# A change to a kernel

A Trainium2 kernel in raw Bass. Each change is traced through the code before it is run; then its result is given, and at the end why.

## The inputs

From the reference program:

~~~python
kernel_name = 'mk_xattn_ffn_d4_seqx_r8_367e93'
~~~

The reference program's inputs, by name, type and shape:

~~~text
x: float32 [4, 512, 128]
ctx_1024: float32 [4, 77, 128]
mask_BxS2_bf1: bool [4, 77]
mask_Bx1xSxS2_fk1: float32 [4, 1, 512, 77]
mask_BxS2_bk0: bool [4, 77]
L0_xattn_Wq: float32 [128, 128]
L0_xattn_bq: float32 [128]
L0_xattn_Wk: float32 [128, 128]
L0_xattn_bk: float32 [128]
L0_xattn_Wv: float32 [128, 128]
L0_xattn_bv: float32 [128]
L0_xattn_Wo: float32 [128, 128]
L0_xattn_bo: float32 [128]
L0_ffn_Wg: float32 [128, 8]
L0_ffn_gamma: float32 [8, 128]
L0_ffn_beta: float32 [8, 128]
L0_ffn_W1: float32 [8, 128, 512]
L0_ffn_b1: float32 [8, 512]
L0_ffn_W2: float32 [8, 512, 128]
L0_ffn_b2: float32 [8, 128]
L1_xattn_ln_x_g: float32 [128]
L1_xattn_ln_x_b: float32 [128]
L1_xattn_ln_l_g: float32 [128]
L1_xattn_ln_l_b: float32 [128]
L1_xattn_qn_g: float32 [64]
L1_xattn_kn_g: float32 [64]
L1_xattn_Wq: float32 [128, 1024]
L1_xattn_Wkv: float32 [128, 2048]
L1_xattn_Wout: float32 [1024, 128]
L1_xattn_bout: float32 [128]
L1_ffn_router_w: float32 [8, 128]
L1_ffn_actor_w1: float32 [50, 128]
L1_ffn_actor_b1: float32 [50]
L1_ffn_actor_w2: float32 [6, 50]
L1_ffn_actor_b2: float32 [6]
L1_ffn_gate_w: float32 [8, 336, 128]
L1_ffn_up_w: float32 [8, 336, 128]
L1_ffn_down_w: float32 [8, 128, 336]
L2_xattn_wq: float32 [128, 128]
L2_xattn_bq: float32 [128]
L2_xattn_wk: float32 [128, 128]
L2_xattn_bk: float32 [128]
L2_xattn_wv: float32 [128, 128]
L2_xattn_bv: float32 [128]
L2_xattn_wo: float32 [128, 128]
L2_xattn_bo: float32 [128]
L2_ffn_P_w: float32 [64, 128]
L2_ffn_U1: float32 [12, 64]
L2_ffn_U2: float32 [12, 64]
L2_ffn_U3: float32 [12, 64]
L2_ffn_W1: float32 [12, 512, 128]
L2_ffn_W2: float32 [12, 128, 512]
L2_ffn_b2: float32 [12, 128]
L3_xattn_ln_gamma: float32 [128]
L3_xattn_ln_beta: float32 [128]
L3_xattn_Wq: float32 [128, 512]
L3_xattn_Wkv: float32 [128, 1024]
L3_xattn_Wout: float32 [512, 128]
L3_ffn_router_w: float32 [128, 8]
L3_ffn_router_b: float32 [8]
L3_ffn_sw1: float32 [128, 256]
L3_ffn_sb1: float32 [256]
L3_ffn_sw2: float32 [256, 128]
L3_ffn_sb2: float32 [128]
L3_ffn_rw1: float32 [8, 128, 256]
L3_ffn_rb1: float32 [8, 256]
L3_ffn_rw2: float32 [8, 256, 128]
L3_ffn_rb2: float32 [8, 128]
~~~

## The kernel

This version passes the check below. Parts that the changes do not touch are left out, as marked.

~~~python
from contextlib import ExitStack
import concourse.bass as bass
from concourse import mybir
F32 = mybir.dt.float32
U8 = mybir.dt.uint8
U32 = mybir.dt.uint32
ALU = mybir.AluOpType
ACT = mybir.ActivationFunctionType
AX = mybir.AxisListType
P = 128
BATCH, SEQ, KEYS = 4, 512, 77
TILES = BATCH * SEQ // P
# ... lines 13 to 21 left out
class Core:
    def __init__(self, nc, ctx, dram, layers):
        self.nc, self.ctx, self.dram, self.layers = nc, ctx, dram, layers
        self.ps = ctx.enter_context(nc.psum_tensor("banks", [P, 8, 512], F32))
# ... lines 26 to 34 left out
    def sb(self, ctx, name, shape, dt=F32):
# ... lines 36 to 89 left out
class Norm:
    def __init__(self, c, ctx, tag, inner_eps=None, gain=None, shift=None, banks=0):
        self.c, self.inner_eps, self.gain, self.shift = c, inner_eps, gain, shift
        self.banks = c.ps[:, banks:banks + HALVES, :]
# ... lines 94 to 107 left out
    def vector(self, dve):
# ... lines 109 to 124 left out
        if self.inner_eps is not None:
            step(dve.tensor_tensor(half, self.var[:], self.rstd[:], ALU.mult))
            step(dve.tensor_tensor(half, half, self.rstd[:], ALU.mult))
            dve.tensor_scalar(spread, half, self.inner_eps, None, ALU.add).then_inc(self.var_ready, 1)
# ... lines 129 to 131 left out
        scale = self.rstd if self.inner_eps is None else self.scale
# ... lines 133 to 140 left out
    def tensor(self, pe):
        for b in range(BATCH):
# ... lines 143 to 145 left out
            for t in range(TPB):
                last = pe.transpose(self.banks[:, b % HALVES, t * P:(t + 1) * P], self.stage[:, b % HALVES, t, :], self.c.ident[:])
            last.then_inc(self.turned, 1)
    def scalar(self, act):
        act.wait_ge(self.var_ready, 1)
        act.activation(self.std[:], self.work[:, 1, :], ACT.Sqrt).then_inc(self.std_ready, 1)
        if self.inner_eps is not None:
            act.wait_ge(self.var_ready, 2)
            act.activation(self.std2[:], self.work[:, 2, :], ACT.Sqrt).then_inc(self.std_ready, 1)
        scale = self.rstd if self.inner_eps is None else self.scale
        act.wait_ge(self.scaled, 1)
        for b in range(BATCH):
# ... lines 158 to 164 left out
            if self.gain is None:
                ins = act.activation(out, self.banks[:, b % HALVES, :], ACT.Copy)
            else:
                ins = act.activation(out, self.banks[:, b % HALVES, :], ACT.Identity, bias=self.shift, scale=self.gain)
            ins.then_inc(self.ready, 1)
    def wait(self, eng, b=BATCH - 1):
        eng.wait_ge(self.ready, b + 1)
def cross_attention(c, tag, H, D, score_scale, mask, **norm_args):
    nc, ps = c.nc, c.ps
    FB = H * D // P
# ... lines 175 to 180 left out
    with ExitStack() as ctx:
# ... lines 182 to 195 left out
        norm = Norm(c, ctx, tag, banks=3 if FB == 1 else 2, **norm_args)
# ... lines 197 to 217 left out
        with nc.Block() as block:
# ... lines 219 to 225 left out
            def _(pool):
# ... lines 227 to 234 left out
                if biased:
                    norm.wait(pool)
# ... lines 237 to 261 left out
            def _(pe):
# ... lines 263 to 271 left out
                norm.tensor(pe)
# ... lines 273 to 340 left out
                norm.wait(pe, 0)
# ... lines 342 to 345 left out
                norm.wait(pe)
# ... lines 347 to 354 left out
            def _(act):
# ... lines 356 to 362 left out
                norm.scalar(act)
# ... lines 364 to 402 left out
            def _(dve):
# ... lines 404 to 420 left out
                norm.vector(dve)
# ... lines 422 to 456 left out
                dve.engine_nop().then_inc(y_added, 1)
# ... lines 458 to 513 left out
class TopTwo:
    E, FIRST = 8, 0
    def __init__(self, c, ctx, norm):
        self.c, self.norm = c, norm
# ... lines 518 to 534 left out
    def vector(self, dve):
        c, norm, step = self.c, self.norm, InOrder(dve, self.order)
        dve.wait_ge(self.scored, 1)
        step(dve.tensor_tensor(self.rows[:], c.ps[:, 7, 0:TILES * self.E].rearrange("p (n e) -> p n e", n=TILES),
                               bcast(norm.std2[:], [None, self.E]), ALU.mult))
# ... lines 540 to 543 left out
        step(dve.tensor_tensor(self.total[:], self.total[:], norm.rstd[:], ALU.mult))
        for n in range(TILES):
            last = dve.tensor_scalar(self.own[:, n, :], c.resid[:, n, :], norm.mean[:, n:n + 1], self.total[:, n:n + 1], ALU.subtract, ALU.mult)
        step(last)
        step(dve.tensor_tensor(c.resid[:], c.resid[:], self.own[:], ALU.add))
class Sampled:
    E, FIRST = 8, 0
    HID, KMAX = 50, 6
    def __init__(self, c, ctx, norm):
# ... lines 553 to 559 left out
        self.keep = c.sb(ctx, "L1f_keep", [P, TILES, self.E])
        self.weight = c.sb(ctx, "L1f_weight", [P, TILES, self.E])
        self.top = TopK(c, ctx, "L1f", self.E, self.E)
        self.pick = TopK(c, ctx, "L1f_pick", 8, 1)
        self.soft = Softmax(c, ctx, "L1f", self.E)
        self.w_in, self.scored, self.order = c.sem("L1f_wr_in"), c.sem("L1f_scored"), c.sem("L1f_route_order")
        self.hid_done, self.hid_ready = c.sem("L1f_actor_done"), c.sem("L1f_actor_ready")
    def sync(self, sp):
        for sb, name in ((self.wr, "L1f_wr"), (self.a1, "L1f_a1"), (self.a2, "L1f_a2")):
            sp.dma_start(sb[:], self.c.dram[name]).then_inc(self.w_in, 16)
    def tensor(self, pe):
        c = self.c
        pe.wait_ge(self.w_in, 48)
        for n in range(TILES):
            last = pe.matmul(c.ps[:, 7, n * self.E:(n + 1) * self.E], c.normT[:, n * P:(n + 1) * P], self.wr[:], start=True, stop=True)
        last.then_inc(self.scored, 1)
        for b in range(BATCH):
            pe.matmul(c.ps[0:self.HID, b, :], self.a1[:], c.normT[:, b * SEQ:(b + 1) * SEQ], start=True, stop=True).then_inc(self.hid_done, 1)
        pe.wait_ge(self.hid_ready, BATCH)
        for n in range(TILES):
            last = pe.matmul(c.ps[:, 6, n * 8:n * 8 + self.KMAX], self.hid[:, n * P:(n + 1) * P], self.a2[:], start=True, stop=True)
        last.then_inc(self.scored, 1)
    def scalar(self, act):
        for b in range(BATCH):
            act.wait_ge(self.hid_done, b + 1)
            act.activation(self.hid[:, b * SEQ:(b + 1) * SEQ], self.c.ps[0:self.HID, b, :], ACT.Gelu_apprx_tanh,
                           bias=self.c.vec("L1f_b1")[0:self.HID]).then_inc(self.hid_ready, 1)
        self.soft.scalar(act)
    def vector(self, dve):
        c, step = self.c, InOrder(dve, self.order)
        step(dve.memset(self.choice[:], -1e30))
        dve.wait_ge(self.scored, 1)
        step(dve.tensor_copy(self.rows[:], c.ps[:, 7, 0:TILES * self.E].rearrange("p (n e) -> p n e", n=TILES)))
        self.soft.vector(dve, step, self.rows[:])
        self.top.find(dve, step, self.soft.exps)
        dve.wait_ge(self.scored, 2)
        logits = self.choice[:, :, 0:self.KMAX]
        step(dve.tensor_tensor(logits, c.ps[:, 6, 0:TILES * 8].rearrange("p (n k) -> p n k", n=TILES)[:, :, 0:self.KMAX],
                               bcast(c.row("L1f_b2")[:, 0:self.KMAX], [TILES, None]), ALU.add))
        step(dve.tensor_scalar(logits, logits, -30.0, 30.0, ALU.max, ALU.min))
        self.pick.find(dve, step, self.choice)
        step(dve.tensor_tensor(self.keep[:], bcast(c.count12[:, 0:self.E], [TILES, None]),
                               bcast(self.pick.placef[:, :, 0], [None, self.E]), ALU.is_le))
        step(dve.tensor_tensor(self.keep[:], self.keep[:], self.top.top[:], ALU.mult))
        self.top.spread(dve, step, self.keep[:], self.weight[:])
class TopProbs:
    E, FIRST = 9, 1
    def __init__(self, c, ctx, norm):
        self.c = c
        self.wr = c.sb(ctx, "L3f_wr", [P, 8])
        self.rows = c.sb(ctx, "L3f_rows", [P, TILES, 8])
        self.weight = c.sb(ctx, "L3f_weight", [P, TILES, 9])
        self.top = TopK(c, ctx, "L3f", 8, 2)
        self.soft = Softmax(c, ctx, "L3f", 8)
        self.w_in, self.scored, self.order = c.sem("L3f_wr_in"), c.sem("L3f_scored"), c.sem("L3f_route_order")
    def sync(self, sp):
        sp.dma_start(self.wr[:], self.c.dram["L3f_wr"]).then_inc(self.w_in, 16)
    def tensor(self, pe):
        pe.wait_ge(self.w_in, 16)
        for n in range(TILES):
            last = pe.matmul(self.c.ps[:, 7, n * 8:(n + 1) * 8], self.c.normT[:, n * P:(n + 1) * P], self.wr[:], start=True, stop=True)
        last.then_inc(self.scored, 1)
    def scalar(self, act):
        self.soft.scalar(act)
    def vector(self, dve):
        c, step = self.c, InOrder(dve, self.order)
        step(dve.memset(self.weight[:], 1.0))
        dve.wait_ge(self.scored, 1)
        step(dve.tensor_tensor(self.rows[:], c.ps[:, 7, 0:TILES * 8].rearrange("p (n e) -> p n e", n=TILES),
                               bcast(c.row("L3f_rb")[:, 0:8], [TILES, None]), ALU.add))
        self.soft.vector(dve, step, self.rows[:])
        self.top.find(dve, step, self.soft.exps)
        self.top.spread(dve, step, self.top.top[:, :, 0:2], self.weight[:, :, 1:9])
def experts(c, tag, router_kind, kind, R, F, inner_eps=None):
    nc, ps = c.nc, c.ps
    gated, folded = kind == "swiglu", kind == "relu"
    W1 = 2 * R * F if gated else R * F
    GAIN, SHIFT = W1 + F, W1 + F + 1
    PACKED = {"relu": SHIFT + 1, "gelu": W1 + F, "swiglu": W1}[kind]
    SLOTS = F if gated else 4
    YBANK = 6 if gated else 4
    func = {"relu": ACT.Relu, "gelu": ACT.Gelu, "swiglu": ACT.Silu}[kind]
    with ExitStack() as ctx:
        norm = Norm(c, ctx, tag, inner_eps)
        route = router_kind(c, ctx, norm)
        E = route.E
        PAIRS = E // HALVES
        tail_expert = E % HALVES
        w1 = c.sb(ctx, f"{tag}_w1", [P, HALVES, PACKED])
        w2 = c.sb(ctx, f"{tag}_w2", [R, HALVES, F, P])
        hid = c.sb(ctx, f"{tag}_hidden", [R, HALVES, F, SEQ])
        w1g = c.sb(ctx, f"{tag}_w1g", [P, HALVES, W1]) if folded else w1
        b1 = c.sb(ctx, f"{tag}_b1", [P, HALVES, F]) if folded else None
        gate = c.sb(ctx, f"{tag}_gate", [R, F, SEQ]) if gated else None
        w_in = c.pair(f"{tag}_w_in")
        hid_done, gate_ready, hid_ready = (c.sem(f"{tag}_{n}") for n in ("hid_done", "gate_ready", "hid_ready"))
        out_done, out_added = c.sem(f"{tag}_out_done"), c.pair(f"{tag}_out_added")
        scaled, shift_done, shift_ready = c.sem(f"{tag}_scaled"), c.sem(f"{tag}_shift_done"), c.sem(f"{tag}_shift_ready")
        if not gated:
            b2 = c.sb(ctx, f"{tag}_b2", [E, P])
            weightT = c.sb(ctx, f"{tag}_weightT", [E, SEQ])
            b2_in, wT_done, wT_ready, b2_done, b2_added = (c.sem(f"{tag}_{n}") for n in ("b2_in", "wT_done", "wT_ready", "b2_done", "b2_added"))
        routed = c.sem(f"{tag}_routed")
        MM = 2 if gated else 1
        def steps(eng, make, use, bias=lambda i: None):
            def run(q, us, after, bias=lambda i: None):
                at = [(q, u, b) for u in us for b in range(BATCH)]
                for i, (now, then) in enumerate(zip(at, at[1:] + [after])):
                    if then is not None:
                        make(*then)
                    use(*now)
                    bias(i)
            with eng.Fori(0, PAIRS - 1) as q:
                run(q, range(HALVES), (q + 1, 0, 0))
            run(PAIRS - 1, range(HALVES), (PAIRS, 0, 0) if tail_expert else None, bias)
            if tail_expert:
                run(PAIRS, range(1), None)
        with nc.Block() as block:
            @block.sync
            def _(sp):
                def load(e, u):
                    sp.dma_start(w1[:, u, :], c.dram[f"{tag}_{'gu' if gated else 'w1'}"][bass.ds(e, 1)].rearrange(
                        "e d g f -> (e d) (g f)" if gated else "e d f -> (e d) f")).then_inc(w_in[u], 16)
                    sp.dma_start(w2[:, u], c.dram[f"{tag}_{'dn' if gated else 'w2'}"][bass.ds(e, 1)].rearrange(
                        "e r f d -> (e r) f d")).then_inc(w_in[u], 16)
                route.sync(sp)
                if not gated:
                    sp.dma_start(b2[:], c.dram[f"{tag}_b2"]).then_inc(b2_in, 16)
                for u in range(HALVES):
                    load(u, u)
                with sp.Fori(1, PAIRS) as q:
                    for u in range(HALVES):
                        sp.wait_ge(out_done, (q * HALVES + u - 1) * BATCH)
                        load(q * HALVES + u, u)
                if tail_expert:
                    sp.wait_ge(out_done, (E - 2) * BATCH)
                    load(E - 1, 0)
            if folded:
                @block.gpsimd
                def _(pool):
                    with pool.Fori(0, PAIRS) as q:
                        for u in range(HALVES):
                            pool.wait_ge(w_in[u], q * 32 + 32)
                            pool.tensor_tensor(w1g[:, u, :], w1[:, u, 0:W1], w1[:, u, GAIN:GAIN + 1].broadcast_to([P, W1]), ALU.mult).then_inc(scaled, 1)
# ... lines 704 to 710 stand in the diff
                    if b == 0:
                        pe.wait_ge(w_in[u], q * 32 + 32)
                        if folded:
                            pe.wait_ge(scaled, e + 1)
                            if not isinstance(e, int) or e > 0:
                                pe.wait_ge(shift_ready, e)
                            for f in range(F):
                                last = pe.matmul(ps[:, 6, f:f + 1], w1[:, u, f * R:(f + 1) * R],
                                                 w1[:, u, SHIFT:SHIFT + 1], start=True, stop=True)
                            last.then_inc(shift_done, 1)
                    if not isinstance(s, int) or s > 0:
                        pe.wait_ge(hid_ready, s * F)
                    for f in range(F):
                        slot = (b * F + f) % SLOTS
                        for m in range(MM):
                            pe.matmul(ps[0:R, m * SLOTS + slot, :], w1g[:, u, (m * F + f) * R:(m * F + f + 1) * R],
                                      c.normT[:, b * SEQ:(b + 1) * SEQ], start=True, stop=True).then_inc(hid_done, 1)
                def result(q, u, b):
                    s = (q * HALVES + u) * BATCH + b
                    pe.wait_ge(hid_ready, s * F + F)
                    pe.wait_ge(out_added[b % 2], (q * HALVES + u) * (BATCH // 2) + b // 2 + 1)
                    for t in range(TPB):
                        for f in range(F):
                            last = pe.matmul(ps[:, YBANK + b % 2, t * P:(t + 1) * P], hid[:, b % 2, f, t * P:(t + 1) * P],
                                             w2[:, u, f, :], start=(f == 0), stop=(f == F - 1))
                    last.then_inc(out_done, 1)
                def bias(i):
                    b = i // 2
                    if i == 0:
                        pe.wait_ge(b2_in, 16)
                        pe.wait_ge(routed, 1)
                    if i % 2 == 0:
                        if b > 0:
                            pe.wait_ge(b2_added, b)
                        for t in range(TPB):
                            last = pe.transpose(ps[0:E, 7, t * P:(t + 1) * P], route.weight[:, b * TPB + t, :], c.ident[:])
                        last.then_inc(wT_done, 1)
                    else:
                        pe.wait_ge(wT_ready, b + 1)
# ... lines 750 to 756 stand in the diff
                if gated:
                    steps(pe, hidden, result)
                else:
                    steps(pe, hidden, result, bias)
            @block.scalar
            def _(act):
                norm.scalar(act)
                def activate(q, u, b):
                    e = q * HALVES + u
                    s = e * BATCH + b
                    if folded and b == 0:
                        act.wait_ge(shift_ready, e + 1)
                    for f in range(F):
                        slot = (b * F + f) % SLOTS
                        act.wait_ge(hid_done, (s * F + f) * MM + 1)
                        if gated:
                            act.activation(gate[:, f, :], ps[0:R, slot, :], func).then_inc(gate_ready, 1)
                        else:
                            bias = b1[:, u, f:f + 1] if folded else w1[:, u, W1 + f:W1 + f + 1]
                            act.activation(hid[:, b % 2, f, :], ps[0:R, slot, :], func, bias=bias).then_inc(hid_ready, 1)
                def bias(i):
                    if i % 2 == 0:
                        act.wait_ge(wT_done, i // 2 + 1)
                        act.activation(weightT[:], ps[0:E, 7, :], ACT.Copy).then_inc(wT_ready, 1)
                activate(0, 0, 0)
                route.scalar(act)
                if gated:
                    steps(act, activate, lambda q, u, b: None)
                else:
                    steps(act, activate, lambda q, u, b: None, bias)
            @block.vector
            def _(dve):
                norm.vector(dve)
                flat = route.weight[:].rearrange("p n e -> p (n e)")
                def add(q, u, b):
                    e = q * HALVES + u
                    s = e * BATCH + b
                    dve.wait_ge(out_done, s + 1)
                    dve.wait_ge(out_added[b % 2], e * (BATCH // 2) + b // 2 + 1)
                    if biased[0]:
                        dve.wait_ge(b2_added, biased[0])
                    for t in range(TPB):
                        n = b * TPB + t
                        last = dve.scalar_tensor_tensor(out=c.resid[:, n, :], in0=ps[:, YBANK + b % 2, t * P:(t + 1) * P],
                                                        scalar=flat[:, bass.ds(n * E + e, 1)], in1=c.resid[:, n, :],
                                                        op0=ALU.mult, op1=ALU.add)
                    last.then_inc(out_added[b % 2], 1)
                def finish_hidden(q, u, b):
                    e = q * HALVES + u
                    s = e * BATCH + b
                    if folded and b == 0:
                        dve.wait_ge(shift_done, e + 1)
                        dve.tensor_tensor(b1[:, u, :], ps[:, 6, 0:F], w1[:, u, W1:W1 + F], ALU.add).then_inc(shift_ready, 1)
                    for f in range(F if gated else 0):
                        dve.wait_ge(gate_ready, s * F + f + 1)
                        dve.wait_ge(hid_done, (s * F + f) * MM + 2)
                        dve.tensor_tensor(hid[:, b % 2, f, :], gate[:, f, :], ps[0:R, SLOTS + f, :], ALU.mult).then_inc(hid_ready, 1)
                biased = [0]
                def bias(i):
                    if i % 2 == 1:
                        b = i // 2
                        x = c.resid[:, b * TPB:(b + 1) * TPB, :]
                        dve.wait_ge(b2_done, b + 1)
# ... lines 820 to 830 stand in the diff
                    steps(dve, finish_hidden, add, bias)
                for h in range(2):
                    dve.wait_ge(out_added[h], E * 2 + 1)
                if not gated:
                    dve.wait_ge(b2_added, BATCH)
def latent_attention(c):
    nc, ps = c.nc, c.ps
    PAIRS, D = 8, 64
    NK = SEQ + KEYS
    KB = 5
    BK = (NK + KB - 1) // KB
    STEPS = 2 * TPB
    TURNS = PAIRS * BATCH
    RING = 4
    AHEAD = 3
    Q, V4, NORMS, Y, V1, KL, KC, NKL = range(STEPS)
    FOR = {Q: 1, V4: 1, NORMS: 1, Y: -1, V1: 1, KL: 2, KC: 2, NKL: 2}
    PROLOGUE = [(KL, 0), (KC, 0), (NKL, 0), (Q, 0), (V4, 0), (NORMS, 0), (V1, 0), (KL, 1), (KC, 1), (NKL, 1)]
    with ExitStack() as ctx:
        norm = Norm(c, ctx, "L1", inner_eps=1e-5, gain=c.vec("L1_lg"), shift=c.vec("L1_lb"))
        keysT = c.sb(ctx, "L1_keysT", [P, BATCH, KB * BK])
        w_all = c.sb(ctx, "L1_w_all", [P, PAIRS + 1, 3, P])
        wq, wk = c.sb(ctx, "L1_wq", [P, P]), c.sb(ctx, "L1_wk", [P, P])
        wo = c.sb(ctx, "L1_wo", [P, PAIRS + 1, P])
        keep, barred = c.sb(ctx, "L1_keep", [P, BATCH, KEYS], U8), c.sb(ctx, "L1_barred", [P, BATCH, KEYS])
        cx, cstage = c.sb(ctx, "L1_cx", [KEYS, BATCH, P]), c.sb(ctx, "L1_cstage", [KEYS, BATCH, P])
        cstats, cwork = c.sb(ctx, "L1_cstats", [KEYS, BATCH, 6]), c.sb(ctx, "L1_cwork", [KEYS, 6, BATCH])
        gains = c.sb(ctx, "L1_gains", [P, 1])
        q2, kT = c.sb(ctx, "L1_q2", [P, 2, 2, SEQ]), c.sb(ctx, "L1_kT", [P, 2, NK])
        v, qinv = c.sb(ctx, "L1_v", [BK, 2, KB, P]), c.sb(ctx, "L1_qinv", [P, 2, STEPS])
        ksq, qsq = c.sb(ctx, "L1_ksq", [P, NK]), c.sb(ctx, "L1_qsq", [P, SEQ])
        kinv, qms = c.sb(ctx, "L1_kinv", [P, NK]), c.sb(ctx, "L1_qms", [P, STEPS])
        top, low, sums, rsums = (c.sb(ctx, f"L1_{n}", [P, RING]) for n in ("top", "low", "sums", "rsums"))
        prob, probT = c.sb(ctx, "L1_prob", [P, RING, KB * BK]), c.sb(ctx, "L1_probT", [BK, RING, KB, P])
        mixedT = c.sb(ctx, "L1_mixedT", [P, SEQ])
        w_in, ctx_in, keep_in, filled, tokens_in = (c.sem(f"L1_{n}") for n in ("w_in", "ctx_in", "keep_in", "filled", "tokens_in"))
        corder, cvar_ready, cstd_ready, cstaged, cturned, ctx_ready = (c.sem(f"L1_{n}") for n in (
            "corder", "cvar_ready", "cstd_ready", "cstaged", "cturned", "ctx_ready"))
        order, act_order, prepared, bias_added = (c.sem(f"L1_{n}") for n in ("order", "act_order", "prepared", "bias_added"))
        w_ready, side_done, side_read, squared = (c.sem(f"L1_{n}") for n in ("w_ready", "side_done", "side_read", "squared"))
        kinv_ready, qinv_ready, k_ready = (c.sem(f"L1_{n}") for n in ("kinv_ready", "qinv_ready", "k_ready"))
        scored, bounded, exped, summed, normed, turned, turn_read, mix_done, mixed_ready = (c.sem(f"L1_{n}") for n in (
            "scored", "bounded", "exped", "summed", "normed", "turned", "turn_read", "mix_done", "mixed_ready"))
        S = [ps[:, 2 * i:2 * i + 2, :].rearrange("p b n -> p (b n)") for i in range(2)]
        PT = ps[0:BK, 4:6, :].rearrange("p b n -> p (b n)")
        O, side = ps[:, 6, :], ps[:, 7, :]
        def use_of(turn, s):
            return len(PROLOGUE) + turn * STEPS + s
        def squares(turn, kind):
            return turn * 3 + {KL: 1, KC: 2, Q: 3}[kind]
        def scalings(turn, kind):
            return turn * 2 + {NKL: 1, NORMS: 2}[kind]
        def turns(eng, body):
            with eng.Fori(0, PAIRS) as p:
                for b in range(BATCH):
                    body(p, b, p * BATCH + b)
        def batch_of(b, kind):
            return (b + FOR[kind]) % BATCH
        with nc.Block() as block:
            @block.sync
            def _(sp):
                sp.dma_start(cx[:], c.dram["ctx"]).then_inc(ctx_in, 16)
                sp.dma_start(keep[:], c.dram["keep_L1"]).then_inc(keep_in, 16)
                weights = c.dram["L1_w"].rearrange("j p w f -> p j w f")
                sp.dma_start(w_all[:, 0:PAIRS], weights).then_inc(w_in, 16)
                sp.dma_start(w_all[:, PAIRS:PAIRS + 1], weights[:, 0:1]).then_inc(w_in, 16)
                out_rows = c.dram["L1_wo"].rearrange("j p d -> p j d")
                sp.dma_start(wo[:, 1:PAIRS + 1], out_rows).then_inc(w_in, 16)
                sp.dma_start(wo[:, 0:1], out_rows[:, 0:1]).then_inc(w_in, 16)
            @block.gpsimd
            def _(pool):
                pool.memset(q2[:], 0.0)
                pool.memset(prob[:], 0.0)
                pool.memset(v[:, 1], 0.0)
                pool.memset(keysT[:, :, NK:KB * BK], 0.0).then_inc(filled, 1)
                pool.memset(probT[:], 0.0).then_inc(turn_read, 1)
                def take_weights(to, p, kind):
                    pool.tensor_copy(to[:], w_all[:, bass.ds(p, 1), kind].rearrange("p j f -> p (j f)")).then_inc(w_ready, 1)
                pool.wait_ge(w_in, 64)
                take_weights(wk, 0, 1)
# ... lines 911 to 921 left out
                norm.wait(pool)
# ... lines 923 to 940 left out
            def _(pe):
# ... lines 942 to 945 left out
                norm.tensor(pe)
# ... lines 947 to 1032 left out
            def _(act):
# ... lines 1034 to 1038 left out
                norm.scalar(act)
                norm.wait(act)
# ... lines 1041 to 1100 left out
            def _(dve):
# ... lines 1102 to 1119 left out
                norm.vector(dve)
# ... lines 1121 to 1187 left out
def mixture_addressed(c):
    nc, ps, tag = c.nc, c.ps, "L2f"
    L, HID, ADDR, K = 12, 512, 64, 3
    FB = HID // P
    BANKS = 4
    TURN = 4
    with ExitStack() as ctx:
        norm = Norm(c, ctx, tag)
# ... lines 1196 to 1213 left out
        with nc.Block() as block:
# ... lines 1215 to 1237 left out
            def _(pe):
                norm.tensor(pe)
                norm.wait(pe)
# ... lines 1241 to 1282 left out
            def _(act):
                norm.scalar(act)
# ... lines 1285 to 1300 left out
            def _(dve):
                norm.vector(dve)
# ... lines 1303 to 1314 left out
                dve.engine_nop().then_inc(third_ready, 1)
# ... lines 1316 to 1349 left out
def program(nc, dram, out, layers=(0, 8)):
    with ExitStack() as ctx:
        c = Core(nc, ctx, dram, layers)
        constants(c)
        steps = [
            lambda: cross_attention(c, "L0", 16, 8, 8 ** -0.5, None),
            lambda: experts(c, "L0f", TopTwo, "relu", P, 4, inner_eps=1e-6),
# ... lines 1357 to 1360 left out
            lambda: cross_attention(c, "L3", 8, 64, 64 ** -0.5, "barred", inner_eps=1e-5, gain=c.vec("L3_g"), shift=c.vec("L3_b")),
# ... lines 1362 to 1391 left out
    both = lambda n: np.concatenate([a[f"L3_ffn_s{n}"][None], a[f"L3_ffn_r{n}"]])
    ctx = a["ctx_1024"]
# ... lines 1394 to 1430 left out
~~~

## The check

Each version is built for the chip and then run in the instruction-level simulator with its race detector on. The run must end, and the outputs must be finite and agree with the reference within bounds. A version can fail by a data race, a semaphore race, a deadlock, NaN or inf, wrong values, a read of memory that it has not written, or a refusal by the build. The simulator fills memory that was never written with NaN and refuses most reads of bytes that still belong to an earlier tile.

## Change 1, to the kernel above

~~~diff
--- before.py
+++ after.py
@@ -704,7 +704,6 @@
             @block.tensor
             def _(pe):
                 norm.tensor(pe)
-                norm.wait(pe)
                 def hidden(q, u, b):
                     e = q * HALVES + u
                     s = e * BATCH + b
@@ -750,7 +749,9 @@
                         for t in range(TPB):
                             last = pe.matmul(ps[:, 7, t * P:(t + 1) * P], weightT[:, t * P:(t + 1) * P], b2[:], start=True, stop=True)
                         last.then_inc(b2_done, 1)
+                norm.wait(pe, 0)
                 hidden(0, 0, 0)
+                norm.wait(pe)
                 if gated:
                     pe.wait_ge(hid_ready, F)
                 route.tensor(pe)
@@ -820,11 +821,16 @@
                         dve.wait_ge(out_added[b % 2], (PAIRS - 1) * HALVES * 2 + (i - b % 2) // 2 + 2)
                         dve.tensor_tensor(x, ps[:, 7, :].rearrange("p (t d) -> p t d", t=TPB), x, ALU.add).then_inc(b2_added, 1)
                         biased[0] += 1
+                def results_may_come():
+                    for h in range(2):
+                        dve.engine_nop().then_inc(out_added[h], 1)
                 finish_hidden(0, 0, 0)
+                if not gated:
+                    results_may_come()
                 route.vector(dve)
                 dve.engine_nop().then_inc(routed, 1)
-                for h in range(2):
-                    dve.engine_nop().then_inc(out_added[h], 1)
+                if gated:
+                    results_may_come()
                 if gated:
                     steps(dve, finish_hidden, add)
                 else:
~~~

### Trace

1. The hunks in order.
   - Hunk 1 (`experts`, `block.tensor`) removes `norm.wait(pe)` after `norm.tensor(pe)`.
   - Hunk 2 puts `norm.wait(pe, 0)` before `hidden(0, 0, 0)` and `norm.wait(pe)` after it. This touches semaphore `ready`, `c.normT` and the PSUM banks `hidden` writes.
   - Hunk 3 (`block.vector`) puts the two `out_added` increments in `results_may_come()`. The ungated form runs it before `route.vector(dve)`, the gated form after the `routed` nop as before.

2. Hunk 1 and 2, the normT read. `wait` is `eng.wait_ge(self.ready, b + 1)`, so `norm.wait(pe, 0)` waits for `ready >= 1`. `norm.scalar` increments `ready` once per batch on the activation itself. `hidden(0, 0, 0)` reads `c.normT[:, b * SEQ:(b + 1) * SEQ]` with b = 0, columns 0 to 511. That is batch 0 only, so this operand fits the new wait. Router reads of all columns come after the second wait, `ready >= 4`.

3. Where does `hidden(0, 0, 0)` write? The target is `ps[0:R, m * SLOTS + slot, :]`, with `slot = (b * F + f) % SLOTS`. For L0f, "relu", R = 128, F = 4 and SLOTS = 4: slots 0, 1, 2, 3, so whole banks 0 to 3 on all 128 partitions. The folded path first writes columns 0 to 3 of bank 6. A gated layer also begins at bank 0.

4. Which banks does the norm use here? `norm = Norm(c, ctx, tag, inner_eps)` gives no `banks`, so the default 0 holds and `self.banks = c.ps[:, banks:banks + HALVES, :]` starts at bank 0. HALVES is defined in lines left out; its uses fix it at 2: `out_added[b % 2]` is counted as `(q * HALVES + u) * (BATCH // 2)`, and the final wait is `E * 2 + 1` with `for h in range(2)`. The norm therefore uses banks 0 and 1: batches 0 and 2 in bank 0, batches 1 and 3 in bank 1. By contrast, `cross_attention` passes `banks=3 if FB == 1 else 2`.

5. Run by hand. PE transposes b = 0 into bank 0, b = 1 into bank 1, b = 2 into bank 0, b = 3 into bank 1, each ending with `last.then_inc(self.turned, 1)`. ACT reads `self.banks[:, b % HALVES, :]` per batch and then does `ins.then_inc(self.ready, 1)`. After its last transpose PE reaches `wait ready >= 1`, met once batch 0 has been read out. Is batch 3 in bank 1 safe from the f = 1 matmul of `hidden(0, 0, 0)`?

6. Could lines 143 to 145, left out, supply the order? They precede the transposes of each batch. A wait there cannot demand the read of batch 3, which needs that very transpose; so the fourth `ready` cannot have been awaited in `norm.tensor`. The unseen lines cannot save bank 1, whatever they say about bank 0.

7. Other waits inside `hidden` for e = 0, s = 0: `pe.wait_ge(w_in[u], q * 32 + 32)` is weight DMA; `pe.wait_ge(scaled, e + 1)` is GpSimd scaling weights after that DMA. `if not isinstance(e, int) or e > 0` skips `shift_ready`, and `if not isinstance(s, int) or s > 0` skips `hid_ready`. None follows ACT's batch 3 read. The f = 1 matmul, `start=True`, overwrites all 512 columns of bank 1 while ACT may be reading them, or before it does. The old `norm.wait(pe)`, `ready >= 4`, was what ordered them. The Trainium skill (PSUM) states that a TensorE write and a ScalarE read on one bank and quadrant at once collide, and asks for a semaphore guard by bank. The second `norm.wait(pe)` stands after the matmuls and protects nothing in them.

8. Hunk 3. For ungated layers `result` may start at `out_added[h] >= 1` before routing ends. It writes banks YBANK + b % 2 = 4 and 5, and printed router reads are of banks 6 and 7 in Sampled, 7 in TopTwo and TopProbs. `add` stays after `route.vector` on the DVE queue and waits on `out_done`. Counts are unchanged: one initial plus E * 2 adds, against `E * 2 + 1`. TopTwo's remaining body is partly left out; nothing printed conflicts.

9. Deadlock check: ACT runs `norm.scalar` to the end before `activate(0, 0, 0)`, and needs only `turned`, already issued. Nothing cyclic appears.

10. Weighing: the unordered PE write of bank 1 against ACT's read of batch 3 exists in the first `experts` layer, L0f, on every schedule as a missing order. Wrong normT values would be its consequence, met later. The forecast is a data race in PSUM, on bank 1 for certain and probably on bank 0 with batch 2.

Verdict before the run: it fails with a data race (chance of passing: 3 in 100).

### Result

The version failed with a data race.

~~~text
PsumBankConflict: PSUM bank conflict (core 0): PE WRITE(banks) and the earlier Activation READ(banks) both use PSUM bank 0, partitions 0-31, and nothing orders them: the earlier instruction is Activation instruction #127 and engine PE is only synchronized with Activation instructions through #126.
Prior Instruction I-1843 : ACT Activation wait:S[L0f_norm_turned]>=3 out=[dt.float32@sb_normT_set+1024:[[2048, 128], [1, 512]]] in=[dt.float32@banks_set:[[4096, 128], [1, 512]], 0, 1, 0] func=ActivationFunctionType.Copy  update:S[L0f_norm_ready]++1
Current Instruction I-1285 :  PE Matmult out=[dt.float32@banks_set:[[4096, 128], [1, 512]]] in=[dt.float32@sb_normT_set:[[2048, 128], [1, 512]], dt.float32@sb_L0f_w1g_set:[[1024, 128], [1, 128]]] start_tensor_calc=True stop_tensor_calc=True tile_size=(128, 128) tile_position=(0, 0)  update:S[L0f_hid_done]++1
~~~

## Trying a fix

Steps 7 and 10 found it: Activation #127, waiting `turned` >= 3 and writing `normT` from 1024, is batch 2 leaving bank 0; PE's f = 0 matmul is unordered behind it. Norm needs banks outside `hidden`'s; `YBANK` and `YBANK + 1` suit both forms and keep the early start.

~~~diff
--- before.py
+++ after.py
@@ -641,5 +641,5 @@
     func = {"relu": ACT.Relu, "gelu": ACT.Gelu, "swiglu": ACT.Silu}[kind]
     with ExitStack() as ctx:
-        norm = Norm(c, ctx, tag, inner_eps)
+        norm = Norm(c, ctx, tag, inner_eps, banks=YBANK)
         route = router_kind(c, ctx, norm)
         E = route.E
~~~

Ungated layers normalize in banks 4 and 5, beside hidden banks 0 to 3 and shift bank 6; the gated layer uses 6 and 7. Router and result writes there follow `ready` >= 4 on PE. Counts stay unchanged. The remaining risk is hunk 3: `add` no longer waits for a nop issued after `route.vector`, so an unawaited last write in the left-out `spread` could show as a race. Passing looks likely. Chance of passing: 85 in 100.

The patched version passed the check.

The pass bears out that moving the norm's banks cures the fault, and the patch leaves the early wait in place; the patched version was not run on a chip. Hunk 3 passed only together with the rest. The forecast's "`add` no longer waits" holds for ungated layers alone: the gated form still calls `results_may_come()` after `route.vector(dve)`. Its doubt about `spread`, and the gated layer's fit below bank 6, rest on left-out lines.

## Why change 1 failed

The rule comes from the message and the PSUM page of the Trainium skill: accesses of two engines to one bank and quadrant need an order, even where the operand that is read is ready. In the passing kernel `norm.wait(pe)`, that is `ready >= 4`, stood before `hidden(0, 0, 0)` and supplied it.

A chip would be exposed too: the page reports PSUM_COLLISION and wrong reads for a TensorE write overlapping a ScalarE read, and PE might even overwrite batch 2 before it is copied. Whether the two overlap in time on a chip was not tried.

The trace in hindsight. Steps 5 to 7 decided it: the early wait covers one batch, while the norm still owns the banks that the matmuls write. The trace held bank 1 certain and bank 0 probable, because lines 143 to 145 are left out; the message settles bank 0. It does not name bank 1, which the patched version frees by the same move.

Step 8 is false in "printed router reads are of banks 6 and 7 in Sampled": ACT also reads `self.c.ps[0:self.HID, b, :]`, banks 0 to 3. These still miss banks 4 and 5. In the patched version the ungated norm uses those two banks itself, and PE's second wait, `norm.wait(pe)`, orders the results behind it.

Step 9 is false in "needs only `turned`": `norm.scalar` also waits for `var_ready` and `scaled`.

Step 4 is right that HALVES is 2, but the `out_added` counts it quotes do not fix it. The eight `bias(i)` calls do, since `run` makes HALVES * BATCH of them and `b = i // 2` must cover the four batches.

To carry over. When a wait for all batches is narrowed to the first, check the banks that the released matmuls write against those from which later batches are still being copied, as well as the operand they read. If the scratch banks are moved instead, check every early write, such as the folded shift's in bank 6.
